# A change to a kernel

A Trainium2 kernel in Tile. Each change is traced through the code before it is run; then its result is given, and at the end why.

## The inputs

From the reference program:

~~~python
kernel_name = 'mk_conv_seq_d2_conv_nchw256_b52492'
def setup_inputs(seed: int = 0):
    np.random.seed(seed)
    _w = jnp.asarray
    def _rec_inputs():
        import jax
        import jax.numpy as jnp
        _gk = jax.random.key(seed)
        x = -0.0005207 + 1.001 * jax.random.normal(jax.random.fold_in(_gk, 1), (2, 256, 64, 64), jnp.float32)
        return x
    x = _rec_inputs()
    def _L0_conv_setup():
        import jax, jax.numpy as jnp
        import numpy as np
        C = 256
        NUM_HEADS = 4
        REDUCTION = 4
        RED = C // REDUCTION
        HEAD_DIM = RED // NUM_HEADS
        SCALE = HEAD_DIM ** (-0.5)
        LN_EPS = 1e-05
        key = jax.random.key(seed)
        ks = jax.random.split(key, 9)
        B, H, W = (2, 64, 64)
        x = jax.random.normal(ks[0], (B, C, H, W), dtype=jnp.float32)
        norm_w = jnp.ones((C,), jnp.float32)
        norm_b = jnp.zeros((C,), jnp.float32)
        qkv_w = jax.random.normal(ks[1], (3 * RED, C), jnp.float32) * C ** (-0.5)
        out_w = jax.random.normal(ks[2], (C, RED), jnp.float32) * RED ** (-0.5)
        conv1_w = jax.random.normal(ks[3], (C // 2, C), jnp.float32) * C ** (-0.5)
        conv1_b = jax.random.normal(ks[4], (C // 2,), jnp.float32) * 0.01
        conv2_w = jax.random.normal(ks[5], (1, C // 2), jnp.float32) * (C // 2) ** (-0.5)
        conv2_b = jax.random.normal(ks[6], (1,), jnp.float32) * 0.01
        gamma = jnp.ones((1,), jnp.float32) * 0.5
        return {'x': x, 'norm_w': norm_w, 'norm_b': norm_b, 'qkv_w': qkv_w, 'out_w': out_w, 'conv1_w': conv1_w, 'conv1_b': conv1_b, 'conv2_w': conv2_w, 'conv2_b': conv2_b, 'gamma': gamma}
    _L0_conv_all = _L0_conv_setup()
    _L0_conv_in = {k: v for k, v in _L0_conv_all.items() if k in ('norm_w', 'norm_b', 'qkv_w', 'out_w', 'conv1_w', 'conv1_b', 'conv2_w', 'conv2_b', 'gamma', )}
    del _L0_conv_all
    def _L1_conv_setup():
        import jax, jax.numpy as jnp
        import numpy as np
        HEADS = 4
        key = jax.random.key(seed)
        ks = jax.random.split(key, 5)
        return {'x': jax.random.normal(ks[0], (2, 256, 64, 64), dtype=jnp.float32), 'w_qkv': jax.random.normal(ks[1], (768, 256), dtype=jnp.float32) * 0.02, 'b_qkv': jax.random.normal(ks[2], (768,), dtype=jnp.float32) * 0.02, 'w_out': jax.random.normal(ks[3], (256, 256), dtype=jnp.float32) * 0.02, 'b_out': jax.random.normal(ks[4], (256,), dtype=jnp.float32) * 0.02}
    _L1_conv_all = _L1_conv_setup()
    _L1_conv_in = {k: v for k, v in _L1_conv_all.items() if k in ('w_qkv', 'b_qkv', 'w_out', 'b_out', )}
    del _L1_conv_all
    return {
        "x": x,
        "L0_conv_norm_w": _L0_conv_in["norm_w"],
        "L0_conv_norm_b": _L0_conv_in["norm_b"],
        "L0_conv_qkv_w": _L0_conv_in["qkv_w"],
        "L0_conv_out_w": _L0_conv_in["out_w"],
        "L0_conv_conv1_w": _L0_conv_in["conv1_w"],
        "L0_conv_conv1_b": _L0_conv_in["conv1_b"],
        "L0_conv_conv2_w": _L0_conv_in["conv2_w"],
        "L0_conv_conv2_b": _L0_conv_in["conv2_b"],
        "L0_conv_gamma": _L0_conv_in["gamma"],
        "L1_conv_w_qkv": _L1_conv_in["w_qkv"],
        "L1_conv_b_qkv": _L1_conv_in["b_qkv"],
        "L1_conv_w_out": _L1_conv_in["w_out"],
        "L1_conv_b_out": _L1_conv_in["b_out"],
    }
~~~

## The kernel

This version passes the check below. Parts that the changes do not touch are left out, as marked.

~~~python
from contextlib import ExitStack
import concourse.bass as bass
import concourse.tile as tile
from concourse import mybir
from concourse.masks import make_identity
from concourse._compat import with_exitstack
F32 = mybir.dt.float32
BF16 = mybir.dt.bfloat16
AF = mybir.ActivationFunctionType
ALU = mybir.AluOpType
AX = mybir.AxisListType
PSUM = bass.MemoryType.PSUM
P = 128
NB = 512
C = 256
CC = C // P
H = 4
D0 = 16
D1 = 64
PR = H // 2
LN_EPS = 1e-5
@with_exitstack
# ... lines 23 to 41 left out
):
    nc = tc.nc
    B, _, N = x.shape
    NJ = N // NB
    NM = N // P
    PB = NB // P
    const = ctx.enter_context(tc.tile_pool(name="const", bufs=1))
    dram = ctx.enter_context(tc.tile_pool(name="dram", bufs=1, space=bass.MemoryType.DRAM))
    small = ctx.enter_context(tc.tile_pool(name="small", bufs=2))
    own0 = ExitStack()
    const0 = own0.enter_context(tc.tile_pool(name="const0", bufs=1))
    res_pool = own0.enter_context(tc.tile_pool(name="res", bufs=2))
    l0 = own0.enter_context(tc.tile_pool(name="l0", bufs=1))
    l0w = own0.enter_context(tc.tile_pool(name="l0w", bufs=2))
    own_prep = ExitStack()
    xpool = own_prep.enter_context(tc.tile_pool(name="xpool", bufs=4))
    const_prep = own_prep.enter_context(tc.tile_pool(name="const_prep", bufs=1))
    q0 = [
        [dram.tile([P, NB], F32, tag=f"q0_{b}_{j}", name=f"q0_{b}_{j}") for j in range(NJ)]
        for b in range(B)
    ]
    dyn0 = [
        [dram.tile([1, NB], F32, tag=f"dyn0_{b}_{j}", name=f"dyn0_{b}_{j}") for j in range(NJ)]
        for b in range(B)
    ]
    x1 = [
        [dram.tile([C, NB], F32, tag=f"x1_{b}_{j}", name=f"x1_{b}_{j}") for j in range(NJ)]
        for b in range(B)
    ]
    att = [dram.tile([C, N], F32, tag=f"att_{b}", name=f"att_{b}") for b in range(B)]
    def load_x(b, j, pool=xpool, tag="x"):
        t = pool.tile([P, CC, NB], F32, tag=tag, name=f"{tag}_{b}_{j}")
        nc.sync.dma_start(
            out=t, in_=x[b, :, bass.ts(j, NB)].rearrange("(c p) n -> p c n", p=P)
        )
        return t
    xs = {(0, 0): load_x(0, 0)}
    def const_load(shape, src, name, pool=const):
        t = pool.tile(shape, F32, tag=name, name=name)
        nc.scalar.dma_start(out=t, in_=src)
        return t
# ... lines 83 to 92 left out
    mean_w = const_prep.tile([P, P], F32, tag="mean_w", name="mean_w")
    nc.gpsimd.memset(mean_w, 1.0 / C)
    eps = const.tile([P, 1], F32, tag="eps", name="eps")
    nc.gpsimd.memset(eps, LN_EPS)
    wpad = []
    for s in range(3):
        t = const_prep.tile([P, CC, P], F32, tag=f"wpad{s}", name=f"wpad{s}")
        nc.gpsimd.memset(t, 0.0)
        wpad.append(t)
    head_one = const.tile([P, 1], F32, tag="head_one", name="head_one")
    nc.gpsimd.memset(head_one, 0.0)
    spread = const0.tile([P, P], F32, tag="spread", name="spread")
# ... lines 105 to 108 left out
    ident = const.tile([P, P], F32, tag="ident", name="ident")
    make_identity(nc, ident)
    def fill_wpad():
        for s in range(3):
            for c in range(CC):
                nc.vector.tensor_copy(
                    wpad[s][:, c, :].rearrange("p (h e) -> p h e", e=32)[:, :, 1 : 1 + D0],
                    qkv_raw[:, c, s * H * D0 : (s + 1) * H * D0].rearrange(
                        "p (h d) -> p h d", d=D0
                    ),
                )
    negmax0 = []
    for i in range(2):
        t = const0.tile([P, PB, P], F32, tag=f"negmax0_{i}", name=f"negmax0_{i}")
        nc.gpsimd.memset(t, 0.0)
        negmax0.append(t)
    def later_load(t, src):
        nc.sync.dma_start(out=t, in_=src)
        return t
    def more_constants():
        gam = later_load(
            const.tile([P, 1], F32, tag="gam", name="gam"), gamma.partition_broadcast(P)
        )
        wo0 = const0.tile([P, C], F32, tag="wo0", name="wo0")
        nc.gpsimd.memset(wo0, 0.0)
        for h in range(H):
            later_load(
                wo0[32 * h + 1 : 32 * h + 1 + D0, :], out_wT[h * D0 : (h + 1) * D0, :]
            )
        return gam, wo0
    def layer1_constants():
        w1 = const.tile([P, CC, 3, C], F32, tag="w1", name="w1")
# ... lines 141 to 148 left out
        wo1 = later_load(
            const.tile([P, CC, C], F32, tag="wo1", name="wo1"), w_outT.rearrange(by_chunk, p=P)
        )
        b1 = const.tile([P, PR, 3], F32, tag="b1", name="b1")
# ... lines 153 to 157 left out
        b1v = later_load(
            const.tile([P, H, D1], F32, tag="b1v", name="b1v"),
            b_qkv_row.rearrange("(h t d) -> t h d", t=3, d=D1)[2].partition_broadcast(P),
        )
        bo1 = later_load(const.tile([P, CC], F32, tag="bo1", name="bo1"), b_out)
        ident16 = const.tile([P, P], BF16, tag="ident16", name="ident16")
        nc.gpsimd.tensor_copy(ident16, ident)
        ones16 = const.tile([P, P], BF16, tag="ones16", name="ones16")
        nc.gpsimd.memset(ones16, 1.0)
        ones = const.tile([P, D1], F32, tag="ones", name="ones")
        nc.gpsimd.memset(ones, 1.0)
        negmax1 = []
        for i in range(2):
            t = const.tile([P, PB, P], BF16, tag=f"negmax1_{i}", name=f"negmax1_{i}")
# ... lines 172 to 174 left out
    seq = tc.keep_in_program_order
    extras = {}
    def at(t, place, step):
        extras.setdefault((t, place), []).append(step)
    def hung(t, place):
        for step in extras.pop((t, place), []):
            step()
# ... lines 182 to 185 left out
    with own0:
        prep = own_prep.enter_context(tc.tile_pool(name="prep", bufs=2))
        own_psum = ExitStack()
        psx = own_psum.enter_context(tc.tile_pool(name="psx", bufs=4, space=PSUM))
        psw = own_psum.enter_context(tc.tile_pool(name="psw", bufs=4, space=PSUM))
        banks = [psx]
        kTs = [l0.tile([P, N], F32, tag=f"kT{b}", name=f"kT_{b}") for b in range(B)]
        vs0 = [l0.tile([P, NM, P], F32, tag=f"v{b}", name=f"v_{b}") for b in range(B)]
        def clear_v(b):
            seq(nc.gpsimd.memset(vs0[b], 0.0))
            ones_at = vs0[b].rearrange("p m (h e) -> p m h e", e=32)[:, :, :, 0:1]
            seq(nc.gpsimd.memset(ones_at, 1.0))
        work, qs0, mxs, pts, avs, dyns, res, facts = {}, {}, {}, {}, {}, {}, {}, {}
        def bank(name):
            return banks[0].tile([P, NB], F32, tag="bank", name=name)
        def prep_bank(name):
            return psw.tile([P, NB], F32, tag="bank", name=name)
        def over_channels(ps, w, xt):
            for c in range(CC):
                seq(nc.tensor.matmul(
                    ps, w[:, c, :], xt[:, c, :], start=(c == 0), stop=(c == CC - 1)
                ))
            return ps
        def prep_load(b, j):
            if (b, j) not in xs:
                xs[b, j] = load_x(b, j)
        def prep_mean(b, j):
            ps = prep_bank(f"mean_{b}_{j}")
            for c in range(CC):
                seq(nc.tensor.matmul(
                    ps, mean_w, xs[b, j][:, c, :], start=(c == 0), stop=(c == CC - 1)
                ))
            work["mean", b, j] = ps
        def prep_center(b, j):
            xc = prep.tile([P, CC, NB], F32, tag="xc", bufs=3, name=f"xc_{b}_{j}")
            sq = prep.tile([P, CC, NB], F32, tag="sq", bufs=1, name=f"sq_{b}_{j}")
            mean = work.pop(("mean", b, j))
            seq(nc.vector.tensor_tensor(
                xc, xs[b, j], mean.unsqueeze(1).to_broadcast([P, CC, NB]), ALU.subtract
            ))
            seq(nc.scalar.activation(sq, xc, AF.Square))
            work["xc", b, j] = xc
            work["sq", b, j] = sq
        def prep_var(b, j):
            ps = prep_bank(f"var_{b}_{j}")
            sq = work.pop(("sq", b, j))
            for c in range(CC):
                seq(nc.tensor.matmul(ps, mean_w, sq[:, c, :], start=(c == 0), stop=(c == CC - 1)))
            work["var", b, j] = ps
        def prep_std(b, j):
            std = prep.tile([P, NB], F32, tag="std", name=f"std_{b}_{j}")
            seq(nc.scalar.activation(std, work.pop(("var", b, j)), AF.Sqrt, bias=eps))
            work["std", b, j] = std
        def prep_rstd(b, j, i):
            std = work["std", b, j]
            seq(nc.vector.reciprocal(std[:, bass.ts(i, P)], std[:, bass.ts(i, P)]))
        def prep_norm(b, j):
            xc = work["xc", b, j]
            std = work.pop(("std", b, j))
            seq(nc.gpsimd.tensor_tensor(
                xc, xc, std.unsqueeze(1).to_broadcast([P, CC, NB]), ALU.mult
            ))
            for c in range(CC):
                seq(nc.gpsimd.tensor_scalar(
                    xc[:, c, :], xc[:, c, :], nw[:, c : c + 1], nb[:, c : c + 1],
                    ALU.mult, ALU.add,
                ))
        def prep_product(b, j, s):
            ps = prep_bank(f"p{s}_{b}_{j}")
            work[s, b, j] = over_channels(ps, wpad[s], work["xc", b, j])
        def prep_keep(b, j, s):
# ... lines 257 to 262 left out
            if (b, j) == (0, 0):
                q = l0w.tile([P, NB], F32, tag="q", bufs=4, name=f"q_{b}_{j}")
                qs0[b, j] = q
            else:
                q = prep.tile([P, NB], F32, tag="qw", name=f"qw_{b}_{j}")
# ... lines 268 to 270 left out
        def prep_values(b, j):
            ps = prep_bank(f"vp_{b}_{j}")
            xc = work.pop(("xc", b, j))
            for i in range(PB):
                for c in range(CC):
                    seq(nc.tensor.matmul(
                        ps[:, bass.ts(i, P)], xc[:, c, bass.ts(i, P)], wpad[2][:, c, :],
                        start=(c == 0), stop=(c == CC - 1),
                    ))
            work["v", b, j] = ps
        def prep_keep_values(b, j):
            ps = work.pop(("v", b, j))
            seq(nc.scalar.copy(
                vs0[b][:, j * PB : (j + 1) * PB, :].rearrange(
                    "p i (h e) -> p i h e", e=32
                )[:, :, :, 1 : 1 + D0],
                ps.rearrange("p (i h e) -> p i h e", h=H, e=32)[:, :, :, 1 : 1 + D0],
            ))
        def prep_gate(b, j):
            work["d1", b, j] = over_channels(prep_bank(f"d1p_{b}_{j}"), c1, xs.pop((b, j)))
        def prep_keep_gate(b, j):
            d1 = prep.tile([P, NB], F32, tag="d1", name=f"d1_{b}_{j}")
            seq(nc.scalar.activation(d1, work["d1", b, j], AF.Relu, bias=c1b))
            work["d1", b, j] = d1
        def prep_dyn(b, j):
            ps = prep_bank(f"dynp_{b}_{j}")
            seq(nc.tensor.matmul(
                ps[:1, :], c2, work.pop(("d1", b, j)), start=True, stop=True
            ))
            work["dyn", b, j] = ps
        def prep_keep_dyn(b, j):
            row = prep.tile([1, NB], F32, tag="dyn", name=f"dynrow_{b}_{j}")
            seq(nc.scalar.activation(
                row, work.pop(("dyn", b, j))[:1, :], AF.Identity, bias=c2b
            ))
            nc.sync.dma_start(out=dyn0[b][j], in_=row)
        def load_q(u):
            b, j = u
            if u not in qs0:
                q = l0w.tile([P, NB], F32, tag="q", bufs=4, name=f"q_{b}_{j}")
                nc.sync.dma_start(out=q, in_=q0[b][j])
                qs0[u] = q
        def maxima(x, g):
            u = b, j = units0[x // NM]
            m, i = divmod(x % NM, PB)
            if u not in mxs:
                mxs[u] = small.tile([P, PB * H, NJ], F32, tag="mx0", name=f"mx0_{b}_{j}")
            for h in (2 * g, 2 * g + 1):
                r = slice(32 * h, 32 * h + 32)
                ps = bank(f"a0_{b}_{j}_{x % NM}_{h}")
                seq(nc.tensor.matmul(
                    ps, qs0[u][r, bass.ts(i, P)], kTs[b][r, bass.ts(m, NB)],
                    start=True, stop=True,
                ))
                seq(nc.vector.tensor_reduce(mxs[u][:, i * H + h, m : m + 1], ps, AX.X, ALU.max))
        def fold(u):
            seq(nc.vector.tensor_reduce(
                negmax0[u[1] % 2].rearrange("p i (h e) -> p (i h) e", e=32)[:, :, 0],
                mxs.pop(u), AX.X, ALU.max, negate=True,
            ))
        def turn(u):
            ps = bank("nm0_{}_{}".format(*u))
            for i in range(PB):
                seq(nc.tensor.matmul(
                    ps[:, bass.ts(i, P)], negmax0[u[1] % 2][:, i, :], ident,
                    start=True, stop=True,
                ))
            work["turn"] = ps
        def shift_q(u):
            seq(nc.vector.tensor_add(qs0[u], qs0[u], work.pop("turn")))
        def weigh(t, g):
            u = b, j = units0[t // NM]
            m = t % NM
            pt = l0w.tile([P, 2, NB], F32, tag="p", bufs=4, name=f"p0_{b}_{j}_{m}_{g}")
            for k in range(2):
                h = 2 * g + k
                r = slice(32 * h, 32 * h + 32)
                ps = ps2.tile([P, NB], F32, tag="s", name=f"s0_{b}_{j}_{m}_{h}")
                seq(nc.tensor.matmul(
                    ps, kTs[b][r, bass.ts(m, P)], qs0[u][r, :], start=True, stop=True
                ))
                seq(nc.scalar.activation(pt[:, k, :], ps, AF.Exp, scale=D0**-0.5))
            pts[t, g] = pt
        def gather(t, half):
            u = b, j = units0[t // NM]
            m = t % NM
            cols = slice(0, NB) if half is None else bass.ts(half, NB // 2)
            if m == 0 and not half:
                avs[u] = psa.tile([P, NB], F32, tag="av", name=f"av0_{b}_{j}")
            for h in range(H):
                seq(nc.tensor.matmul(
                    avs[u][32 * h : 32 * h + 32, cols],
                    vs0[b][:, m, 32 * h : 32 * h + 32],
# ... lines 364 to 372 left out
            if m == NM - 1:
                a = l0w.tile([P, NB], F32, tag="avs", name=f"avs0_{b}_{j}")
                seq(nc.scalar.copy(a, avs[u]))
                avs[u] = a
        def load_residual(u):
            b, j = u
            res[u] = load_x(b, j, res_pool, "res")
            dyns[u] = l0w.tile([P, NB], F32, tag="dyn", bufs=1, name=f"dyn_{b}_{j}")
            nc.sync.dma_start(out=dyns[u], in_=dyn0[b][j].partition_broadcast(P))
        def sums(u):
            b, j = u
            ps = bank(f"sums0_{b}_{j}")
            seq(nc.tensor.matmul(ps, spread, avs[u], start=True, stop=True))
            f = l0w.tile([P, NB], F32, tag="f", bufs=1, name=f"f0_{b}_{j}")
            facts[u] = f, ps
        def keep_sums(u):
            f, ps = facts[u]
            seq(nc.scalar.copy(f, ps))
        def invert(u, i):
            f, _ = facts[u]
            seq(nc.vector.reciprocal(f[:, bass.ts(i, P)], f[:, bass.ts(i, P)]))
        def scale(u):
            f, _ = facts.pop(u)
            seq(nc.gpsimd.tensor_tensor(f, f, dyns.pop(u), ALU.mult))
            seq(nc.gpsimd.tensor_tensor(avs[u], avs[u], f, ALU.mult))
        def project(u, c):
            b, j = u
            ps = bank(f"o0_{b}_{j}_{c}")
            seq(nc.tensor.matmul(ps, wo0[:, bass.ts(c, P)], avs[u], start=True, stop=True))
            work["o", c] = ps
        def add_x(u, c):
            xt = res[u]
            seq(nc.vector.scalar_tensor_tensor(
                xt[:, c, :], work.pop(("o", c)), gam, xt[:, c, :], ALU.mult, ALU.add
            ))
        def finish(u):
            b, j = u
            avs.pop(u)
            xt = res.pop(u)
            seq(nc.scalar.activation(xt, xt, AF.Tanh, scale=0.5))
            seq(nc.gpsimd.tensor_scalar(xt, xt, 0.5, 0.5, ALU.mult, ALU.add))
            nc.sync.dma_start(out=x1[b][j].rearrange("(c p) n -> p c n", p=P), in_=xt)
        for n, u in enumerate(units0):
            t0 = n * NM
            at(t0 - LEAD0 - 8, "start", lambda u=u: load_q(u))
            at(t0 - 4, "end", lambda u=u: fold(u))
            at(t0 - 3, "end", lambda u=u: turn(u))
            at(t0 - 2, "start", lambda u=u: shift_q(u))
            at(t0 + 12, "start", lambda u=u: load_residual(u))
            at(t0 + NM + 1, "end", lambda u=u: sums(u))
            at(t0 + NM + 2, "start", lambda u=u: keep_sums(u))
            for i in range(PB):
                at(t0 + NM + 3 + i, "middle", lambda u=u, i=i: invert(u, i))
            at(t0 + NM + 6, "end", lambda u=u: scale(u))
            for c in range(CC):
                at(t0 + NM + 9 + 2 * c, "end", lambda u=u, c=c: project(u, c))
                at(t0 + NM + 10 + 2 * c, "start", lambda u=u, c=c: add_x(u, c))
            at(t0 + NM + 13, "end", lambda u=u: finish(u))
        blocks = [(b, j) for b in range(B) for j in range(NJ)]
        for n in range(len(blocks) + 3):
            def block(k):
                return blocks[n - k] if 0 <= n - k < len(blocks) else None
            def first_maxima(i):
                x = 2 * (n - 3) + i
                if 0 <= x < NM:
                    for g in (1, 0):
                        maxima(x, g)
# ... lines 440 to 482 left out
        ps1 = own_psum.enter_context(tc.tile_pool(name="ps1", bufs=4, space=PSUM))
        ps2 = own_psum.enter_context(tc.tile_pool(name="ps2", bufs=3, space=PSUM))
        psa = own_psum.enter_context(tc.tile_pool(name="psa", bufs=1, space=PSUM))
# ... lines 486 to 488 left out
        for step in range(-LEAD0 - 16, NM - LEAD0):
            for place in ("start", "middle", "end"):
                hung(step, place)
        for t in range(-LEAD0 + NM, max(t for t, _ in extras) + 1):
# ... lines 493 to 506 left out
            if 0 <= t - 1 < END0:
                gather(t - 1, None if whole else 1)
            hung(t, "end")
        assert not extras
        own_psum.close()
    units = [(b, g, j) for b in range(B) for g in range(PR) for j in range(NJ)]
    GS = NM // 2
    NG = NM // GS
    LAG = GS // 2 + 2
    US = NM // 2
    END = len(units) * US
    w1, wo1, b1, b1v, bo1, ident16, ones16, ones, negmax1 = layer1
    LATE = len(units) * NM - 2 * LAG
    with (
        tc.tile_pool(name="l1", bufs=2) as l1,
        tc.tile_pool(name="l1o", bufs=1) as l1o,
        tc.tile_pool(name="psp", bufs=2, space=PSUM) as psp,
        tc.tile_pool(name="psb", bufs=1, space=PSUM) as psb,
        tc.tile_pool(name="psv", bufs=1, space=PSUM) as psv,
        tc.tile_pool(name="psm", bufs=1, space=PSUM) as psm,
    ):
        own_ring = ExitStack()
        ring = own_ring.enter_context(tc.tile_pool(name="ring", bufs=2 * LAG + 4))
        ks, vs, qs1, rmax, negs, mrows, shifts = {}, {}, {}, {}, {}, {}, {}
        raws, accs, avs1, srows, losts, joined, halves, loaded = {}, {}, {}, {}, {}, {}, {}, {}
        rts = [None, None]
        outs = {}
        last_att = []
        first, begun = {}, set()
        def misc(name):
            return psm.tile([P, NB], F32, tag="misc", name=name)
        def fetch(key, src, tag, bufs):
            t = l1.tile([P, CC, NB], F32, tag=tag, bufs=bufs, name=f"{tag}_{key}")
            nc.sync.dma_start(out=t, in_=src.rearrange("(c p) n -> p c n", p=P))
            loaded[key] = t
        def with_x(t, place, key, b, j, step):
            at(t - 3, "start", lambda: fetch(key, x1[b][j], "xb", 3))
            at(t, place, lambda: step(loaded.pop(key)))
        def project(xt, g, t, name):
            ps = misc(name)
            for c in range(CC):
                seq(nc.tensor.matmul(
                    ps, w1[:, c, t, bass.ts(g, P)], xt[:, c, :],
                    start=(c == 0), stop=(c == CC - 1),
                ))
            return ps
        def keys(b, g, i, xt):
            k = l1o.tile([P, NB], F32, tag=f"k{i}", name=f"k1_{b}_{g}_{i}")
            ks[b, g, i] = k, project(xt, g, 1, f"k1p_{b}_{g}_{i}")
        def keep_keys(b, g, i):
            k, ps = ks[b, g, i]
            seq(nc.scalar.activation(k, ps, AF.Identity, bias=b1[:, g, 1:2]))
            ks[b, g, i] = k
        def queries(u, xt):
            b, g, j = u
            q = l1.tile([P, NB], F32, tag="q", name=f"q1_{b}_{g}_{j}")
            qs1[u] = q, project(xt, g, 0, f"q1p_{b}_{g}_{j}")
        def keep_queries(u):
            b, g, j = u
            q, ps = qs1[u]
            seq(nc.scalar.activation(q, ps, AF.Identity, bias=b1[:, g, 0:1]))
            qs1[u] = q
        def values(b, g, i, xt):
            ps = misc(f"v1p_{b}_{g}_{i}")
            for k in range(PB):
                for c in range(CC):
                    seq(nc.tensor.matmul(
                        ps[:, bass.ts(k, P)], xt[:, c, bass.ts(k, P)], w1[:, c, 2, bass.ts(g, P)],
                        start=(c == 0), stop=(c == CC - 1),
                    ))
            vs[b, g, i] = ps
        def keep_values(b, g, i):
            v = l1o.tile([P, PB, 2, D1], F32, tag=f"v{i}", name=f"v1_{b}_{g}_{i}")
            seq(nc.scalar.copy(v.rearrange("p i h d -> p (i h d)"), vs[b, g, i]))
            vs[b, g, i] = v
        def score(t):
            u = b, g, j = units[t // NM]
            m = t % NM
            ps = psp.tile([P, 2, NB], F32, tag="pair", name=f"s1_{b}_{g}_{j}_{m}")
            for k in range(2):
                r = slice(k * D1, (k + 1) * D1)
                seq(nc.tensor.matmul(
                    ps[:, k, :], ks[b, g, m // PB][r, bass.ts(m % PB, P)], qs1[u][r, :],
                    start=True, stop=True,
                ))
            return ps
        def keep(t, ps):
            u = b, g, j = units[t // NM]
            m = t % NM
            raw = ring.tile([P, 2, NB], F32, tag="raw", name=f"raw_{b}_{g}_{j}_{m}")
            raws[t] = raw
            n = m // GS
            if m > 0:
                before = raws[t - 1] if m == 1 else rmax[u, (m - 1) // GS]
                if (u, n) not in rmax:
                    rmax[u, n] = l1.tile([P, 2, NB], F32, tag="rmax", name=f"rmax_{b}_{g}_{j}_{n}")
                seq(nc.vector.tensor_tensor(rmax[u, n], ps, before, ALU.max))
            seq(nc.scalar.copy(raw, ps))
        def turn_max(u, n, k):
            b, g, j = u
            ps = misc(f"rt_{b}_{g}_{j}_{n}_{k}")
            for i in range(PB):
                seq(nc.tensor.transpose(
                    ps[:, bass.ts(i, P)], rmax[u, n][:, k, bass.ts(i, P)], ident
                ))
            rts[k] = ps
        def fold(u, n, k):
            b, g, j = u
            if k == 0:
                negs[u, n] = small.tile(
                    [P, 2, PB], F32, tag="negs", bufs=2 * NG, name=f"negs_{b}_{g}_{j}_{n}"
                )
            seq(nc.vector.tensor_reduce(
                negs[u, n][:, k, :], rts[k].rearrange("p (i m) -> p i m", m=P), AX.X, ALU.max,
                negate=True,
            ))
        def split(u, n):
            b, g, j = u
            nm = negs[u, n]
            to = negmax1[n % 2].rearrange("p i (k e) -> p k i e", e=D1)
            rest = small.tile([P, 2, PB], F32, tag="rest1", name=f"rest1_{b}_{g}_{j}_{n}")
            seq(nc.gpsimd.tensor_copy(to[:, :, :, 0], nm))
            seq(nc.gpsimd.tensor_tensor(rest, nm, to[:, :, :, 0], ALU.subtract))
            seq(nc.gpsimd.tensor_copy(to[:, :, :, 1], rest))
            seq(nc.gpsimd.tensor_tensor(to[:, :, :, 2], rest, to[:, :, :, 1], ALU.subtract))
            if n == 1:
                lost = small.tile([P, 2, PB], F32, tag="lost", name=f"lost_{b}_{g}_{j}")
# ... lines 634 to 636 left out
        def turn(u, n):
            b, g, j = u
            ps = misc(f"nm1p_{b}_{g}_{j}_{n}")
            for i in range(PB):
                seq(nc.tensor.matmul(
                    ps[:, bass.ts(i, P)], negmax1[n % 2][:, i, :], ident16,
                    start=True, stop=True,
                ))
            mrows[u, n] = l1.tile([P, NB], BF16, tag="mrow", name=f"mrow_{b}_{g}_{j}_{n}")
            seq(nc.scalar.copy(mrows[u, n], ps))
        def spread_shift(u, n):
            b, g, j = u
            ps = psb.tile([P, 2, NB], F32, tag="shift", name=f"shift_{b}_{g}_{j}_{n}")
            row = mrows.pop((u, n))
            for k in range(2):
                r = slice(k * D1, (k + 1) * D1)
                seq(nc.tensor.matmul(ps[:, k, :], ones16[r, :], row[r, :], start=True, stop=True))
            shifts[u, n] = ps
        def shift(t):
            u = units[t // NM]
            seq(nc.vector.tensor_tensor(
                raws[t], raws[t], shifts[u, t % NM // GS], ALU.add
            ))
        def on_tensor(t):
            return t >= LATE and t % 2 == 1
        def weigh(t):
            u = b, g, j = units[t // NM]
            m = t % NM
            n = m // GS
            p = raws[t]
            seq(nc.scalar.activation(p, p, AF.Exp, scale=D1**-0.5))
            if on_tensor(t):
                return
            if (u, n) not in first:
                first[u, n] = p
            elif (u, n) not in accs:
                accs[u, n] = l1.tile(
                    [P, 2, NB], F32, tag="acc", bufs=3, name=f"acc_{b}_{g}_{j}_{n}"
                )
                seq(nc.gpsimd.tensor_tensor(accs[u, n], first[u, n], p, ALU.add))
            else:
                seq(nc.gpsimd.tensor_tensor(accs[u, n], accs[u, n], p, ALU.add))
        def gather(t):
            u = b, g, j = units[t // NM]
            m = t % NM
            n = m // GS
            if m % GS == 0:
                avs1[u, n] = psv.tile([P, NB], F32, tag="av", name=f"av1_{b}_{g}_{j}_{n}")
            v = vs[b, g, m // PB]
            for k in range(2):
                seq(nc.tensor.matmul(
                    avs1[u, n][k * D1 : (k + 1) * D1, :], v[:, m % PB, k, :], raws[t][:, k, :],
                    start=(m % GS == 0), stop=(m % GS == GS - 1),
                ))
            raws.pop(t - 1, None)
            if on_tensor(t):
                if u not in srows:
                    srows[u] = psp.tile([P, 2, NB], F32, tag="pair", name="late_sums")[:, 0, :]
                for k in range(2):
                    r = D1 * n + 32 * k
                    seq(nc.tensor.matmul(
                        srows[u][r : r + 32, :], ones[:, :32], raws[t][:, k, :],
                        start=r not in begun, stop=False, skip_group_check=True,
                    ))
                    begun.add(r)
            if m % GS == GS - 1:
                a = l1.tile([P, NB], F32, tag="avs", name=f"avs1_{b}_{g}_{j}_{n}")
                seq(nc.scalar.copy(a, avs1.pop((u, n))))
                avs1[u, n] = a
        def total(u):
            b, g, j = u
            late = u in srows
            if not late:
                srows[u] = misc(f"sum1_{b}_{g}_{j}")
            for n in range(NG):
                for k in range(2):
                    r = D1 * n + 32 * k
                    seq(nc.tensor.matmul(
                        srows[u][r : r + 32, :], ones[:, :32], accs[u, n][:, k, :],
                        start=not late, stop=True, skip_group_check=late,
                    ))
        def keep_total(u):
            b, g, j = u
            row = l1.tile([P, NB], F32, tag="srow", bufs=1, name=f"srow_{b}_{g}_{j}")
            seq(nc.scalar.copy(row, srows[u]))
            srows[u] = row
            seq(nc.scalar.activation(losts[u], losts[u], AF.Exp, scale=D1**-0.5))
        def turned(a, name):
            ps = misc(name)
            for i in range(PB):
                seq(nc.tensor.transpose(ps[:, bass.ts(i, P)], a[:, bass.ts(i, P)], ident))
            return ps.rearrange("p (i k d) -> p i k d", k=2, d=D1)
        def turn_total(u):
            srows[u] = turned(srows[u], "sumt_{}_{}_{}".format(*u))
        def factors(u):
            b, g, j = u
            ps = srows.pop(u)
            lost = losts.pop(u).rearrange("p k i -> p i k")
            s = small.tile([P, PB, 2], F32, tag="sum1", name=f"sum1_{b}_{g}_{j}")
            seq(nc.vector.tensor_tensor(s, ps[:, :, 0, ::32], lost, ALU.mult))
            seq(nc.vector.tensor_tensor(s, s, ps[:, :, 1, ::32], ALU.add))
            f = small.tile([P, NG, PB, 2], F32, tag="f1", name=f"f1_{b}_{g}_{j}")
            seq(nc.vector.reciprocal(f[:, 1], s))
            seq(nc.gpsimd.tensor_tensor(f[:, 0], f[:, 1], lost, ALU.mult))
            joined[u] = f
        def turn_sums(u, n):
            avs1[u, n] = turned(avs1[u, n], "turned_{}_{}_{}_{}".format(*u, n))
        def rows(u, n):
            b, g, j = u
            ps = avs1.pop((u, n))
            r = l1.tile([P, PB, 2, D1], F32, tag="rows", name=f"rows_{b}_{g}_{j}_{n}")
            seq(nc.vector.tensor_tensor(
                r, ps, joined[u][:, n].unsqueeze(3).to_broadcast([P, PB, 2, D1]), ALU.mult
            ))
            if n == 1:
# ... lines 752 to 754 left out
            seq(nc.gpsimd.tensor_tensor(r, r, halves.pop(u), ALU.add))
            bias = b1v[:, 2 * g : 2 * g + 2, :].unsqueeze(1).to_broadcast([P, PB, 2, D1])
            seq(nc.gpsimd.tensor_tensor(r, r, bias, ALU.add))
            if last_att:
                for k in range(2):
                    c = ((2 * g + k) * N + j * NB) // D1 % P
                    for i in range(PB):
                        (nc.sync if k else nc.scalar).dma_start(
                            out=last_att[0][c + 2 * i : c + 2 * i + 2, :].rearrange(
                                "q (s d) -> q s d", d=D1
                            ),
                            in_=r[:, i, k, :],
                        )
                return
            to = att[b].rearrange("(h q) (s d) -> h (q s) d", h=H, d=D1)
            for k in range(2):
                nc.sync.dma_start(
                    out=to[2 * g + k, bass.ts(j, NB), :].rearrange("(i q) d -> q i d", q=P),
                    in_=r[:, :, k, :],
                )
        def project_out(b, j, o, ps):
            for c in range(CC):
                seq(nc.tensor.matmul(
                    ps, wo1[:, c, bass.ts(o, P)], loaded["ao", b, j][:, c, :],
                    start=(c == 0), stop=(c == CC - 1),
                ))
            outs[b, j, o] = ps
        def output(b, j, o):
            xt = loaded["xo", b, j]
            seq(nc.vector.scalar_tensor_tensor(
                xt[:, o, :], outs.pop((b, j, o)), bo1[:, o : o + 1], xt[:, o, :], ALU.add, ALU.add
            ))
            if o == CC - 1:
                nc.sync.dma_start(
                    out=out[b, :, bass.ts(j, NB)].rearrange("(c p) n -> p c n", p=P), in_=xt
                )
        def fetch_output(b, j):
            fetch(("xo", b, j), x1[b][j], "xo", 2)
            fetch(("ao", b, j), att[b][:, bass.ts(j, NB)], "ao", 2)
        KEYS_AT = (-7, -5, -4, -3, -1, 1, 2, 3)
        VALUES_AT = (7, 9, 10, 11, 12, 13, 15, 17)
        for n, u in enumerate(units):
            b, g, j = u
            t0 = n * US
            if j == 0:
                for i in range(NJ):
                    with_x(
                        t0 + KEYS_AT[i], "early", ("k", b, g, i), b, i,
                        lambda xt, b=b, g=g, i=i: keys(b, g, i, xt),
                    )
                    at(t0 + KEYS_AT[i], "early end", lambda b=b, g=g, i=i: keep_keys(b, g, i))
                    with_x(
                        t0 + VALUES_AT[i], "early", ("v", b, g, i), b, i,
                        lambda xt, b=b, g=g, i=i: values(b, g, i, xt),
                    )
                    at(t0 + VALUES_AT[i], "early end", lambda b=b, g=g, i=i: keep_values(b, g, i))
            with_x(t0 - 2, "late", ("q", u), b, j, lambda xt, u=u: queries(u, xt))
            at(t0 - 1, "start", lambda u=u: keep_queries(u))
            for k in range(NG):
                t1 = t0 + (k + 1) * GS // 2
                at(t1, "early", lambda u=u, k=k: turn_max(u, k, 0))
                at(t1, "early end", lambda u=u, k=k: fold(u, k, 0))
                at(t1, "late", lambda u=u, k=k: turn_max(u, k, 1))
                at(t1, "late end", lambda u=u, k=k: (fold(u, k, 1), split(u, k)))
                at(t1 + 1, "late", lambda u=u, k=k: turn(u, k))
                at(t1 + 2, "early", lambda u=u, k=k: spread_shift(u, k))
            t1 = t0 + US + GS // 2
            at(t1 + 4, "early", lambda u=u: total(u))
            at(t1 + 4, "early end", lambda u=u: keep_total(u))
            at(t1 + 5, "early", lambda u=u: turn_total(u))
            at(t1 + 5, "early end", lambda u=u: factors(u))
            at(t1 + 5, "late", lambda u=u: turn_sums(u, 1))
            at(t1 + 5, "late end", lambda u=u: rows(u, 1))
            at(t1 + 6, "early", lambda u=u: turn_sums(u, 0))
            at(t1 + 6, "early end", lambda u=u: rows(u, 0))
            if b < B - 1 and (g, j) == (PR - 1, NJ - 1):
                for i in range(NJ):
                    t1 = t0 + US + (i + 4) * GS // 2
                    at(t1 - 3, "start", lambda b=b, i=i: fetch_output(b, i))
                    for o in range(CC):
                        at(
                            t1 + 3 + 4 * o, "early",
                            lambda b=b, i=i, o=o: project_out(b, i, o, misc(f"o1_{b}_{i}_{o}")),
                        )
                        at(t1 + 3 + 4 * o, "late end", lambda b=b, i=i, o=o: output(b, i, o))
        last_x, first_half = [], []
        def fetch_last(i):
            b = B - 1
            tag, bufs = (("xb", 3), ("xo", 2), ("ao", 2))[(i >= 3) + (i >= 5)]
            t = l1.tile([P, CC, NB], F32, tag=tag, bufs=bufs, name=f"x_last_{i}")
            nc.sync.dma_start(out=t, in_=x1[b][i].rearrange("(c p) n -> p c n", p=P))
            last_x.append(t)
        def fetch_first_half():
            for i in range(NJ):
                t = l1o.tile([P, NB], F32, tag=f"k{i}", name=f"att_first_{i}")
                nc.sync.dma_start(out=t, in_=att[B - 1][:P, bass.ts(i, NB)])
                first_half.append(t)
        def last_output():
            own_ring.close()
            tail = own_tail.enter_context(tc.tile_pool(name="tail", bufs=1))
            b = B - 1
            a = tail.tile([P, N], F32, tag="att", name="last_att")
            for k in range(2):
                r, n = k * D1, D1 - NB // D1
                nc.sync.dma_start(out=a[r : r + n, :], in_=att[b][P + r : P + r + n, :])
            last_att.append(a)
            t = tail.tile([P, CC, NB], F32, tag="xo", name="x_last")
            nc.sync.dma_start(out=t, in_=x1[b][NJ - 1].rearrange("(c p) n -> p c n", p=P))
            last_x.append(t)
        def project_half(j, c, a):
            ps = psp.tile([P, 2, NB], F32, tag="pair", name=f"o1_{c}_{j}")
            for o in range(CC):
                seq(nc.tensor.matmul(
                    ps[:, o, :], wo1[:, c, bass.ts(o, P)], a, start=True, stop=True
                ))
            for o in range(CC):
                x = last_x[j][:, o, :]
                if c == 0:
                    seq(nc.vector.scalar_tensor_tensor(
                        x, ps[:, o, :], bo1[:, o : o + 1], x, ALU.add, ALU.add
                    ))
                else:
                    seq(nc.vector.tensor_tensor(x, ps[:, o, :], x, ALU.add))
        own_tail = ExitStack()
        for i in range(NJ - 1):
            at(END - 12 + 2 * i, "start", lambda i=i: fetch_last(i))
        at(END, "late end", lambda: fetch_first_half())
        at(END + LAG, "late end", lambda: last_output())
        FILL = {
            (END + GS // 2 + 4, "early end"): (0, 1), (END + GS // 2 + 5, "early end"): (2, 3),
            (END + GS // 2 + 5, "late end"): (4, 5), (END + GS // 2 + 6, "early end"): (6, 7),
        }
        times = [t for t, _ in extras]
        for t in range(min(times), max(times) + 1):
            inside, behind = 0 <= t < END, 0 <= t - LAG < END
            pair = (2 * t, 2 * t + 1)
            scores = [score(c) for c in pair] if inside else []
            if 0 <= t - LAG - 1 < END:
                weigh(pair[1] - 2 * LAG - 2)
            hung(t, "start")
            hung(t, "early")
            if inside:
                keep(pair[0], scores[0])
            if behind:
                shift(pair[0] - 2 * LAG)
                weigh(pair[0] - 2 * LAG)
            hung(t, "early end")
            for j in FILL.get((t, "early end"), ()):
                project_half(j, 0, first_half[j])
            if inside:
                keep(pair[1], scores[1])
            if 0 <= t - LAG - 1 < END:
                for c in pair:
                    gather(c - 2 * LAG - 2)
            hung(t, "late")
            hung(t, "late end")
            for j in FILL.get((t, "late end"), ()):
                project_half(j, 0, first_half[j])
            if behind:
                shift(pair[1] - 2 * LAG)
        assert not extras
        for j in range(NJ):
            project_half(j, 1, last_att[0][:, bass.ts(j, NB)])
            nc.sync.dma_start(
                out=out[B - 1, :, bass.ts(j, NB)].rearrange("(c p) n -> p c n", p=P),
                in_=last_x[j],
            )
        own_tail.close()
def kernel(**inputs):
# ... lines 924 to 928 left out
    def columns(v, rows):
        return v.reshape(-1, rows).T
    laid = {
# ... lines 932 to 941 left out
        "w_qkvT": a["L1_conv_w_qkv"].T,
        "b_qkv_col": columns(a["L1_conv_b_qkv"], D1),
        "b_qkv_row": a["L1_conv_b_qkv"],
        "w_outT": a["L1_conv_w_out"].T,
# ... lines 946 to 949 left out
    for name, v in laid.items():
        v = np.ascontiguousarray(v)
        arrays[f"in_{name}_dram"] = v
        args.append(
            nc.dram_tensor(
# ... lines 955 to 957 left out
    args.append(
        nc.dram_tensor("out_0_dram", (b, c, hh * ww), F32, kind="ExternalOutput").ap()
# ... lines 960 to 965 left out
~~~

## The check

Each version is built for the chip and then run in the instruction-level simulator with its race detector on. The run must end, and the outputs must be finite and agree with the reference within bounds. A version can fail by a data race, a semaphore race, a deadlock, NaN or inf, wrong values, a read of memory that it has not written, or a refusal by the build. The simulator fills memory that was never written with NaN and refuses most reads of bytes that still belong to an earlier tile. Tile gives a tile its slot at its first write; tiles of one tag take their slots in the order in which the code first writes them, while other ready work may be reordered; a deadlock over slots is found when the kernel is built.

## Change 1, to the kernel above

~~~diff
--- before.py
+++ after.py
@@ -531,6 +531,16 @@
         raws, accs, avs1, srows, losts, joined, halves, loaded = {}, {}, {}, {}, {}, {}, {}, {}
         rts = [None, None]
         outs = {}
+        halves_of = {}
+        kd, vd = (
+            {
+                (b, g, i): dram.tile(
+                    [P, NB], F32, tag=f"{name}_{b}_{g}_{i}", name=f"{name}_{b}_{g}_{i}"
+                )
+                for b in range(B) for g in range(PR) for i in range(NJ) if (b, g) != (0, 0)
+            }
+            for name in ("kd", "vd")
+        )
         last_att = []
         first, begun = {}, set()
         def misc(name):
@@ -542,13 +552,14 @@
         def with_x(t, place, key, b, j, step):
             at(t - 3, "start", lambda: fetch(key, x1[b][j], "xb", 3))
             at(t, place, lambda: step(loaded.pop(key)))
+        def project_in(ps, xt, g, t, c):
+            seq(nc.tensor.matmul(
+                ps, w1[:, c, t, bass.ts(g, P)], xt[:, c, :], start=(c == 0), stop=(c == CC - 1)
+            ))
         def project(xt, g, t, name):
             ps = misc(name)
             for c in range(CC):
-                seq(nc.tensor.matmul(
-                    ps, w1[:, c, t, bass.ts(g, P)], xt[:, c, :],
-                    start=(c == 0), stop=(c == CC - 1),
-                ))
+                project_in(ps, xt, g, t, c)
             return ps
         def keys(b, g, i, xt):
             k = l1o.tile([P, NB], F32, tag=f"k{i}", name=f"k1_{b}_{g}_{i}")
@@ -566,19 +577,57 @@
             q, ps = qs1[u]
             seq(nc.scalar.activation(q, ps, AF.Identity, bias=b1[:, g, 0:1]))
             qs1[u] = q
+        def values_in(ps, xt, g, k):
+            for c in range(CC):
+                seq(nc.tensor.matmul(
+                    ps[:, bass.ts(k, P)], xt[:, c, bass.ts(k, P)], w1[:, c, 2, bass.ts(g, P)],
+                    start=(c == 0), stop=(c == CC - 1),
+                ))
         def values(b, g, i, xt):
             ps = misc(f"v1p_{b}_{g}_{i}")
             for k in range(PB):
-                for c in range(CC):
-                    seq(nc.tensor.matmul(
-                        ps[:, bass.ts(k, P)], xt[:, c, bass.ts(k, P)], w1[:, c, 2, bass.ts(g, P)],
-                        start=(c == 0), stop=(c == CC - 1),
-                    ))
+                values_in(ps, xt, g, k)
             vs[b, g, i] = ps
         def keep_values(b, g, i):
             v = l1o.tile([P, PB, 2, D1], F32, tag=f"v{i}", name=f"v1_{b}_{g}_{i}")
             seq(nc.scalar.copy(v.rearrange("p i h d -> p (i h d)"), vs[b, g, i]))
             vs[b, g, i] = v
+        def next_keys(b, g, i, c):
+            if c == 0:
+                halves_of["k"] = misc(f"k1p_{b}_{g}_{i}")
+            project_in(halves_of["k"], loaded["kv", b, g, i], g, 1, c)
+        def store_keys(b, g, i):
+            k = l1.tile([P, NB], F32, tag="kv", name=f"k1s_{b}_{g}_{i}")
+            seq(nc.scalar.activation(
+                k, halves_of.pop("k"), AF.Identity, bias=b1[:, g, 1:2]
+            ))
+            nc.sync.dma_start(out=kd[b, g, i], in_=k)
+        def next_values(b, g, i, k):
+            if k == 0:
+                halves_of["v"] = misc(f"v1p_{b}_{g}_{i}")
+            for n in (k, k + 1):
+                values_in(halves_of["v"], loaded["kv", b, g, i], g, n)
+        def store_values(b, g, i):
+            loaded.pop(("kv", b, g, i))
+            v = l1.tile([P, NB], F32, tag="kv", name=f"v1s_{b}_{g}_{i}")
+            seq(nc.scalar.copy(v, halves_of.pop("v")))
+            nc.sync.dma_start(out=vd[b, g, i], in_=v)
+        def load_keys(b, g, i):
+            k = l1o.tile([P, NB], F32, tag=f"k{i}", name=f"k1_{b}_{g}_{i}")
+            nc.sync.dma_start(out=k, in_=kd[b, g, i])
+            ks[b, g, i] = k
+        def load_values(b, g, i):
+            v = l1o.tile([P, PB, 2, D1], F32, tag=f"v{i}", name=f"v1_{b}_{g}_{i}")
+            nc.sync.dma_start(out=v.rearrange("p i h d -> p (i h d)"), in_=vd[b, g, i])
+            vs[b, g, i] = v
+        def next_queries(u, c):
+            b, g, j = u
+            if c == 0:
+                q = l1.tile([P, NB], F32, tag="q", name=f"q1_{b}_{g}_{j}")
+                qs1[u] = q, misc(f"q1p_{b}_{g}_{j}")
+            project_in(qs1[u][1], loaded["q", u], g, 0, c)
+            if c == CC - 1:
+                loaded.pop(("q", u))
         def score(t):
             u = b, g, j = units[t // NM]
             m = t % NM
@@ -790,13 +839,13 @@
                 )
         def fetch_output(b, j):
             fetch(("xo", b, j), x1[b][j], "xo", 2)
-            fetch(("ao", b, j), att[b][:, bass.ts(j, NB)], "ao", 2)
+            fetch(("ao", b, j), att[b][:, bass.ts(j, NB)], "ao", 1)
         KEYS_AT = (-7, -5, -4, -3, -1, 1, 2, 3)
         VALUES_AT = (7, 9, 10, 11, 12, 13, 15, 17)
         for n, u in enumerate(units):
             b, g, j = u
             t0 = n * US
-            if j == 0:
+            if n == 0:
                 for i in range(NJ):
                     with_x(
                         t0 + KEYS_AT[i], "early", ("k", b, g, i), b, i,
@@ -808,8 +857,28 @@
                         lambda xt, b=b, g=g, i=i: values(b, g, i, xt),
                     )
                     at(t0 + VALUES_AT[i], "early end", lambda b=b, g=g, i=i: keep_values(b, g, i))
-            with_x(t0 - 2, "late", ("q", u), b, j, lambda xt, u=u: queries(u, xt))
-            at(t0 - 1, "start", lambda u=u: keep_queries(u))
+                with_x(t0 - 2, "late", ("q", u), b, j, lambda xt, u=u: queries(u, xt))
+                at(t0 - 1, "start", lambda u=u: keep_queries(u))
+            else:
+                at(t0 - 5, "start", lambda u=u, b=b, j=j: fetch(("q", u), x1[b][j], "xb", 3))
+                at(t0 - 2, "late", lambda u=u: next_queries(u, 0))
+                at(t0 - 1, "early", lambda u=u: next_queries(u, 1))
+                at(t0 - 1, "early end", lambda u=u: keep_queries(u))
+            if n < len(units) - NJ:
+                to = (*units[n + NJ][:2], j)
+                at(t0 + 1, "start", lambda to=to: fetch(
+                    ("kv", *to), x1[to[0]][to[2]], "xb", 3
+                ))
+                for c in range(CC):
+                    at(t0 + 4 + c, "early", lambda to=to, c=c: next_keys(*to, c))
+                at(t0 + 5, "early end", lambda to=to: store_keys(*to))
+                second = (t0 + 6, "late") if n == 0 else (t0 + 7, "early")
+                at(t0 + 6, "early", lambda to=to: next_values(*to, 0))
+                at(*second, lambda to=to: next_values(*to, 2))
+                at(second[0], second[1] + " end", lambda to=to: store_values(*to))
+                t1 = (n // NJ * NJ + NJ - 1) * US
+                at(t1 + 2 * j + 2, "start", lambda to=to: load_keys(*to))
+                at(t1 + 2 * j + 3 + LAG, "start", lambda to=to: load_values(*to))
             for k in range(NG):
                 t1 = t0 + (k + 1) * GS // 2
                 at(t1, "early", lambda u=u, k=k: turn_max(u, k, 0))
@@ -830,17 +899,17 @@
             if b < B - 1 and (g, j) == (PR - 1, NJ - 1):
                 for i in range(NJ):
                     t1 = t0 + US + (i + 4) * GS // 2
-                    at(t1 - 3, "start", lambda b=b, i=i: fetch_output(b, i))
+                    at(t1, "start", lambda b=b, i=i: fetch_output(b, i))
                     for o in range(CC):
                         at(
-                            t1 + 3 + 4 * o, "early",
+                            t1 + 3 + 4 * o, ("early", "late")[o],
                             lambda b=b, i=i, o=o: project_out(b, i, o, misc(f"o1_{b}_{i}_{o}")),
                         )
                         at(t1 + 3 + 4 * o, "late end", lambda b=b, i=i, o=o: output(b, i, o))
         last_x, first_half = [], []
         def fetch_last(i):
             b = B - 1
-            tag, bufs = (("xb", 3), ("xo", 2), ("ao", 2))[(i >= 3) + (i >= 5)]
+            tag, bufs = (("xb", 3), ("xo", 2), ("ao", 1))[(i >= 3) + (i >= 5)]
             t = l1.tile([P, CC, NB], F32, tag=tag, bufs=bufs, name=f"x_last_{i}")
             nc.sync.dma_start(out=t, in_=x1[b][i].rearrange("(c p) n -> p c n", p=P))
             last_x.append(t)
@@ -858,9 +927,10 @@
                 r, n = k * D1, D1 - NB // D1
                 nc.sync.dma_start(out=a[r : r + n, :], in_=att[b][P + r : P + r + n, :])
             last_att.append(a)
-            t = tail.tile([P, CC, NB], F32, tag="xo", name="x_last")
-            nc.sync.dma_start(out=t, in_=x1[b][NJ - 1].rearrange("(c p) n -> p c n", p=P))
-            last_x.append(t)
+            for i in range(NJ - 2, NJ):
+                t = tail.tile([P, CC, NB], F32, tag=f"xo{i}", name=f"x_last_{i}")
+                nc.sync.dma_start(out=t, in_=x1[b][i].rearrange("(c p) n -> p c n", p=P))
+                last_x.append(t)
         def project_half(j, c, a):
             ps = psp.tile([P, 2, NB], F32, tag="pair", name=f"o1_{c}_{j}")
             for o in range(CC):
@@ -876,7 +946,7 @@
                 else:
                     seq(nc.vector.tensor_tensor(x, ps[:, o, :], x, ALU.add))
         own_tail = ExitStack()
-        for i in range(NJ - 1):
+        for i in range(NJ - 2):
             at(END - 12 + 2 * i, "start", lambda i=i: fetch_last(i))
         at(END, "late end", lambda: fetch_first_half())
         at(END + LAG, "late end", lambda: last_output())
~~~

### Trace

1. The diff, hunk by hunk.
 - New `halves_of`, and new DRAM dicts `kd`, `vd`: 24 tiles each of [P, NB] F32, one tag each, for every (b, g) but (0, 0).
 - `project` is split into `project_in`, one matmul per channel chunk c.
 - `values` is split into `values_in`. New steps `next_keys`, `store_keys`, `next_values`, `store_values`, `load_keys`, `load_values`, `next_queries` use the PSUM tag `misc`, the new SBUF tag `kv` (2 slots), and the old tags `k{i}`, `v{i}`, `q`.
 - Tag `ao` drops from 2 slots to 1.
 - Keys and values are computed in place only for n == 0; later groups go through DRAM.
 - Queries for n > 0 are split over `(t0 - 2, "late")` and `(t0 - 1, "early")`, and kept at `(t0 - 1, "early end")`.
 - `fetch_output` moves from `t1 - 3` to `t1`; `project_out` for o = 1 moves to "late".
 - `fetch_last` covers 6 blocks instead of 7; `tail` holds two blocks, tags `xo6` and `xo7`.

2. Constants. N = 4096, NJ = 8, NM = 32, GS = 16, NG = 2, LAG = 10, US = 16, 32 units, END = 512. One step runs, FILL apart: scores, weigh, "start", "early", first keep, shift and weigh, "early end", second keep, gather, "late", "late end", second shift.

3. SBUF space. Dropping one `ao` slot frees 2*512*4 = 4096 bytes. Tag `kv` adds 2 * 2048 = 4096 bytes, so the growth of `l1` is 0. The tail pool opens after `own_ring.close()` frees 24 * 4096 = 98304 bytes, and needs 16384 + 2*4096 = 24576. Space closes.

4. Who writes `kd` and `vd`? For n = 0, `to` = (0, 1, 0): `store_keys` at step 5 and `store_values` at step 6. For n = 7, t0 = 112: keys are stored at step 117 and values at 119. The group's loads use t1 = 112: keys i at 114 + 2i, values i at 125 + 2i. Key 0 was stored at step 5, key 7 at 117 and is loaded at 128. Each name is written before its read; both are Tile tiles, so the write-to-read dependency is tracked.

5. Do the loads overwrite tiles still in use? In unit 7, key chunk i is scored at steps 112+2i and 113+2i; the load is at 114+2i "start". Value chunk i is gathered at 123+2i and 124+2i; the load is at 125+2i. The new key 0 is first scored at step 128, the new value 0 first gathered at 139. Each load comes after the old tile's last reader and before its own first reader.

6. Operands. `store_keys` activates PSUM to SBUF on ScalarE with a per-partition bias, `store_values` copies PSUM to SBUF on ScalarE, and the DMAs move SBUF to DRAM or back. No DMA or GpSimd touches PSUM, in accordance with the Trainium skill's page on PSUM.

7. The tag `misc`: `psm` has `bufs=1`, and `misc` is its only tag. A tile split over two hung steps must not have another `misc` tile first written between its pieces. The steady users, modulo 16: `turn_max` at 0 and 8 (early to early end, late to late end), `turn` at 1 and 9 late, `total` at 12 early, `turn_total` at 13 early, `turn_sums` at 13 late and 14 early. The new keys hold it from 4 early to 5 early end, the new values from 6 early to 7 early end, the queries from 14 late to 15 early end. None of these intersect.

8. Output users of `misc`: n = 15 gives t0 = 240 and t1 = 288 + 8i. For o = 0, steps 3 and 11 modulo 16, early to late end; for o = 1, steps 7 and 15, late to late end. The o = 1 bank starts after `store_values` at 7 early end and after `keep_queries` at 15 early end. This is clear.

9. The first group also has in-place users: KEYS_AT up to step 3 and VALUES_AT = 7, 9, 10, 11, 12, 13, 15, 17, each early to early end. The keys' step 3 ends before the new key bank at 4. The n = 0 special case puts the second half of the values at (6, "late") and the store at "late end", ahead of the user at 7. Does the step at 15 meet the query split of unit 1?

10. Unit 1: t0 = 16. `at(t0 - 2, "late", lambda u=u: next_queries(u, 0))` is step 14 late. It takes `misc("q1p_0_0_1")` and issues the c = 0 matmul. The c = 1 matmul is at step 15 "early", and the reader `keep_queries` at step 15 "early end". Unit 0 has registered `values(0, 0, 6)` at (15, "early"), since VALUES_AT[6] = 15 and t0 = 0.

11. Order within (15, "early"): `extras.setdefault(...).append(step)` keeps registration order. n = 0 registers its values before n = 1 registers `next_queries(u, 1)`. The traced order on TensorE is then:
 - 14 late: q1p, c = 0 (slot taken).
 - 15 early: `ps = misc("v1p_0_0_6")`, eight matmuls through `values_in`, the first of which needs the only `misc` slot.
 - 15 early: q1p, c = 1.
 - 15 early end: `keep_values` reads v1p, then `keep_queries` reads q1p.

12. Can the slot be released? The q1p tile is released only after all its accessors: the c = 1 matmul and the ScalarE activation. Both come after v1p's first matmul. Each matmul is wrapped in `seq`, which is `tc.keep_in_program_order`, so c = 1 cannot move ahead of v1p's matmuls. v1p waits for q1p's release, and q1p's release waits for a matmul queued behind v1p. This is a cycle. Before the change, queries were complete at 14 late and read at (15, "start"), before the values at 15 early.

13. Could the registration order or the branch avoid it? `if n == 0` still uses VALUES_AT unchanged, and unit 1 goes to the `else` branch. Nothing shifts step 15 for unit 1 as `second` does for n = 0. The collision is unconditional.

14. Remaining places. Tag `xb`, 3 slots: the n = 0 kv fetch at 1 is last read at 6 late, before the fetch at 7 needs it; the unit 1 query fetch at 11 is released at 15, and the fetch at 14 can use v4's slot, read at 12. Tag `ao`, 1 slot: i is fetched at t1, last read at t1 + 7 late, and the next fetch is at t1 + 8. `last_x` gets blocks 0 to 5, then 6 and 7 at step 522, before FILL uses (6, 7) at 526. The left-out lines of `rows` and `split` add nothing to step 15.

15. Weighing. The data movement through `kd` and `vd` is in order and space is unchanged. The one fault is the single `misc` bank at step 15: unit 1's half-built query projection holds it while `values(0, 0, 6)` asks for it ahead of the second half. It is certain on every schedule, and it should surface as a slot deadlock when the kernel is built.

Verdict before the run: it deadlocks (chance of passing: 3 in 100).

### Result

The version deadlocked.

~~~text
DeadlockException: Deadlock detected!
Tile xo_('xo', 0, 2)_28202 (needed by I-28203, InstDMACopy from kernel.py::550) is waiting for a slot of tag 'xo' of pool 'l1' (bufs=2); all of that tag's slots are held by xo_('xo', 0, 0)_27695, xo_('xo', 0, 1)_27937.
Tile k1_0_1_0_22413 (needed by I-22414, InstDMACopy from kernel.py::617) is waiting for a slot of tag 'k0' of pool 'l1o' (bufs=1); all of that tag's slots are held by k1_0_0_0_18982.
Tile v1_0_1_0_22733 (needed by I-22734, InstDMACopy from kernel.py::621) is waiting for a slot of tag 'v0' of pool 'l1o' (bufs=1); all of that tag's slots are held by v1_0_0_0_19167.
Tile xb_('kv', 0, 1, 1)_19485 (needed by I-19486, InstDMACopy from kernel.py::550) is waiting for a slot of tag 'xb' of pool 'l1' (bufs=3); all of that tag's slots are held by xb_('q', (0, 0, 1))_19277, xb_('v', 0, 0, 6)_19313, xb_('v', 0, 0, 7)_19381.
Tile v1p_0_0_6_19408 (needed by I-19409, InstMatmult from kernel.py::582) is waiting for a slot of tag 'misc' of pool 'psm' (bufs=1); all of that tag's slots are held by q1p_0_0_1_19397.
If the tiles on a line above must be live at the same time, raise bufs= for their tag or give some of them another tag.
  line 1031, in kernel: with tile.TileContext(nc) as tc:
~~~

## Trying a fix

Steps 10 to 12 found this: `v1p_0_0_6_19408` waits for the one `misc` slot held by `q1p_0_0_1_19397`; the other four lines stand behind that cycle. `values(0, 0, 6)` must leave step 15; 14 "early" is free, and the query split stays.

~~~diff
--- before.py
+++ after.py
@@ -842,5 +842,5 @@
             fetch(("ao", b, j), att[b][:, bass.ts(j, NB)], "ao", 1)
         KEYS_AT = (-7, -5, -4, -3, -1, 1, 2, 3)
-        VALUES_AT = (7, 9, 10, 11, 12, 13, 15, 17)
+        VALUES_AT = (7, 9, 10, 11, 12, 13, 14, 17)
         for n, u in enumerate(units):
             b, g, j = u
~~~

`v1p_0_0_6` now opens and closes at 14 before `q1p_0_0_1` opens at 14 "late"; unit 0's sums need `misc` only from 28. The `xb` fetch moves to 11, just ahead of unit 1's query fetch, and both are read in that order. Value chunk 6 is first gathered at 23. The risk is a second slot cycle, or a fault in the new DRAM round trip, that this deadlock hid; none appears in the recount. Chance of passing: 88 in 100.

The patched version passed the check.

The pass confirms that the overlap at step 15 was the fault and that the other four printed waits fall with it. The patched version was not run on a chip. The patch cures the fault by a change of place in program order alone: values block 6 moves one step earlier and the query split stays. No other printed place needs mending. The move of `fetch_output` and the `kd` and `vd` round trip passed only as part of the whole.

## Why change 1 failed

The deciding rule comes from the code and the message: a slot is released only after all accessors of its tile, while `seq` keeps TensorE's program order, so a one-slot bank must not be asked for between two pieces of the tile that holds it. Before the change these lines were protected because `queries` issued both matmuls at 14 "late" and `keep_queries` read the bank at (15, "start"), ahead of the values.

On a chip. The build stops while the instructions are being ordered, so no program exists and nothing reaches a chip.

The trace in hindsight. Steps 10 to 12 decided it. One side claim in step 14 is false: "the fetch at 14 can use v4's slot, read at 12". In the failing version the v6 fetch at 12 takes v4's slot; the v7 fetch at 14 takes v5's, read at 13. That step's conclusion about `xb` still stands. Its remark that the left-out lines of `rows` and `split` "add nothing to step 15" fits the printed schedule, in which unit 0 runs `split` at steps 8 and 16 and `rows` at 29 and 30. The pass of the patched version settles, for the check, the doubts on space, the single `ao` slot and the `kd` and `vd` round trip.

To carry over. When a projection into a single-slot PSUM tag is split over two scheduled steps, list every user of that tag between the halves. Include one-off users of the first group and the registration order within a shared step.
